# A change to a kernel

A Trainium2 kernel in raw Bass. Each change is traced through the code before it is run; then its result is given, and at the end why.

## The inputs

From the reference program:

~~~python
kernel_name = 'mk_decoder_postln_d2_seqx_r8_3a38f2'
~~~

The reference program's inputs, by name, type and shape:

~~~text
x: float32 [16, 64, 512]
ctx_4096: float32 [16, 64, 512]
mask_1x1xSxS2_ff0: float32 [1, 1, 64, 64]
L0_attn_wq: float32 [4096, 512]
L0_attn_wk: float32 [1024, 512]
L0_attn_wv: float32 [1024, 512]
L0_attn_wo: float32 [512, 4096]
L0_xattn_Wq: float32 [512, 64]
L0_xattn_Wkv: float32 [1024, 64]
L0_xattn_Wout: float32 [64, 512]
L0_xattn_b_out: float32 [64]
L0_xattn_g: float32 [1, 64, 1]
L0_ffn_gate_q: int32 [1792, 512]
L0_ffn_gate_s: float32 [1792, 4]
L0_ffn_up_q: int32 [1792, 512]
L0_ffn_up_s: float32 [1792, 4]
L0_ffn_down_q: int32 [512, 1792]
L0_ffn_down_s: float32 [512, 14]
L1_attn_w_qkv: float32 [512, 6144]
L1_attn_w_o: float32 [4096, 512]
L1_xattn_q_proj_w: float32 [4096, 512]
L1_xattn_k_proj_w: float32 [1024, 512]
L1_xattn_v_proj_w: float32 [1024, 512]
L1_xattn_o_proj_w: float32 [512, 4096]
L1_xattn_q_norm_w: float32 [128]
L1_xattn_k_norm_w: float32 [128]
L1_ffn_W_base: float32 [512, 512]
L1_ffn_b_base: float32 [512]
L1_ffn_W_gate: float32 [8, 512]
L1_ffn_W_thr: float32 [512]
L1_ffn_b_thr: float32 [1]
L1_ffn_A_w: float32 [8, 16, 512]
L1_ffn_B_w: float32 [8, 512, 16]
~~~

## The kernel

This version passes the check below. Parts that the changes do not touch are left out, as marked.

~~~python
from contextlib import ExitStack
import concourse.bass as bass
from concourse import mybir
F32 = mybir.dt.float32
F32R = mybir.dt.float32r
I32 = mybir.dt.int32
ALU = mybir.AluOpType
ACT = mybir.ActivationFunctionType
AX_X = mybir.AxisListType.X
P = 128
B, S, DM = 16, 64, 512
TOK = B * S
NT = TOK // P
KT = DM // P
NKV, G, HD = 8, 4, 128
HALF = TOK // 2
EPS = 1e-5
XH, XD = 8, 64
XW = XH * XD
FI = 1792
FSTEP = 256
NF = FI // FSTEP
E_, R_ = 8, 16
GC = E_ * R_ + E_ + 2
NEG = -1.0e30
def wait(eng, sem, n):
    if isinstance(n, int) and n <= 0:
        return
    eng.wait_ge(sem, n)
def carry_waits(eng, waits_passed):
    eng.sem_inc(waits_passed, 1)
def units(rms):
    q = [("q", g, n) for n in range(2) for g in range(G)]
    if rms:
        return [("kv", 0, n) for n in range(4)] + q
    return [("k", 0, 0), ("k", 0, 1)] + q + [("v", 0, 0), ("v", 0, 1)]
def events(text):
    out = []
    for word in text.split():
        age = word.count("-")
        word = word.rstrip("-")
        out.append((word[:2], int(word[2:]), age))
# ... lines 43 to 55 stand in the diff
    return [e for e in ev if attend or not e[2]]
def later(events, kinds, by):
    out, held = [], []
    for e in events:
        if e[0] in kinds:
            held.append([by, e])
            continue
        out.append(e)
        for h in held:
            h[0] -= 1
        while held and held[0][0] <= 0:
            out.append(held.pop(0)[1])
    return out + [h[1] for h in held]
def program(nc, a):
    with ExitStack() as ctx:
        def sem(name):
            return ctx.enter_context(nc.semaphore(name))
        def keep(name, shape, dt=F32):
            return ctx.enter_context(nc.sbuf_tensor(name, shape, dt))
        X = keep("X", [P, NT * DM])
        xTh = keep("xTh", [P, KT, TOK], F32R)
        xTl = keep("xTl", [P, KT, TOK], F32R)
        cTh = keep("cTh", [P, KT, TOK], F32R)
        cTl = keep("cTl", [P, KT, TOK], F32R)
        ident = keep("ident", [P, P])
        st6 = keep("st6", [P, NT, 6])
        mv = keep("mv", [P, NT, 2])
        var_eps = keep("var_eps", [P, NT])
        rstd = keep("rstd", [P, NT])
        mhalf = keep("mhalf", [P, 32])
        onecol = keep("onecol", [P, 16])
        banks = ctx.enter_context(nc.psum_tensor("banks", [P, 8 * 512], F32))
        pb = [banks[:, i * 512:(i + 1) * 512] for i in range(8)]
        PVB = (pb[5], pb[7])
        def wo_bank(t, tail):
            return pb[3] if tail and t % 2 else pb[6]
        with ExitStack() as sa:
            def sb(name, shape, dt=F32):
                return sa.enter_context(nc.sbuf_tensor(name, shape, dt))
            wh = sb("wh", [P, 6, KT, P], F32R)
            wl = sb("wl", [P, 6, KT, P], F32R)
            q_sb = sb("q_sb", [P, 8, G * S])
            k_sb = sb("k_sb", [P, TOK])
            kst = sb("kst", [P, NT, HD])
            sq = sb("sq", [P, 8, 2 * S])
            raw = sb("raw", [P, 5, 512])
            woh = sb("woh", [P, G, DM], F32R)
            wol = sb("wol", [P, G, DM], F32R)
            vh = sb("vh", [P, NT, HD], F32R)
            vl = sb("vl", [P, NT, HD], F32R)
            pth = sb("pth", [P, G * P], F32R)
            ptl = sb("ptl", [P, G * P], F32R)
            oth = sb("oth", [P, 2, 2 * G, P], F32R)
            otl = sb("otl", [P, 2, 2 * G, P], F32R)
            vst = sb("vst", [P, NT, HD])
            sc_sb = sb("sc_sb", [P, 4, 8, S])
            smax = sb("smax", [P, 4, 8])
            ssum = sb("ssum", [P, 4, 8])
            rs = sb("rs", [P, 4, 8])
            bias = sb("bias", [P, 2, S])
            junk = sb("junk", [P, HD])
            kss = sb("kss", [P, NT])
            kms = sb("kms", [P, NT])
            rk = sb("rk", [P, NT])
            qms = sb("qms", [P, 4, 8])
# ... lines 121 to 126 stand in the diff
            x_wraw = sb("x_wraw", [P, 2, XW])
            x_wh = sb("x_wh", [P, 2, XW], F32R)
            x_wl = sb("x_wl", [P, 2, XW], F32R)
            x_xh = sb("x_xh", [P, DM], F32R)
            x_xl = sb("x_xl", [P, DM], F32R)
            x_craw = sb("x_craw", [P, DM])
            x_ch = sb("x_ch", [P, DM], F32R)
            x_cl = sb("x_cl", [P, DM], F32R)
            x_wv = sb("x_wv", [P, 4, S])
            x_wo = sb("x_wo", [P, 4, S])
            x_woc = sb("x_woc", [P, 4, S])
            x_wos = sb("x_wos", [P, 4])
            x_u = sb("x_u", [64, XH * S])
            x_bg = sb("x_bg", [P, 2])
            x_bc = sb("x_bc", [P, 1])
            x_blk = sb("x_blk", [P, P])
            x_eps = sb("x_eps", [P, 1])
            x_ek = sb("x_ek", [P, 4, 512])
            x_e = sb("x_e", [P, 4, 512])
            x_en = sb("x_en", [P, 4, 512])
            x_ekT = sb("x_ekT", [P, 2, 4, 512])
            x_q = sb("x_q", [P, 2, 4, 512])
            x_ct = sb("x_ct", [P, 2, KT, XD])
            x_knm = sb("x_knm", [P, 8])
            x_kz = sb("x_kz", [P, 8])
            x_krz = sb("x_krz", [P, 8])
            x_qmx = sb("x_qmx", [P, 2, 2 * XH])
            x_qs = sb("x_qs", [P, 2, 2 * XH])
            x_qr = sb("x_qr", [P, 2, 2 * XH])
            x_gt = sb("x_gt", [64, 2, 512])
            x_m = sb("x_m", [P, 4, 2, P])
            x_oc = sb("x_oc", [P, DM])
            x_sq = sb("x_sq", [P, DM])
            x_sd = sb("x_sd", [P, DM])
            x_rd = sb("x_rd", [P, DM])
            x_y = sb("x_y", [P, DM])
            x_r = sb("x_r", [P, DM])
            x_xn = sb("x_xn", [P, DM])
        with ExitStack() as sf:
            def sb(name, shape, dt=F32):
                return sf.enter_context(nc.sbuf_tensor(name, shape, dt))
            f_q = sb("f_q", [P, 3, 1024], I32)
            f_s = sb("f_s", [P, 3, 1024])
            f_sg = sb("f_sg", [P, 2, HALF])
            f_w = sb("f_w", [P, 3, 1024])
            f_wh = sb("f_wh", [P, 3, 1024], F32R)
            f_wl = sb("f_wl", [P, 3, 1024], F32R)
            f_it = sb("f_it", [P, 2, HALF])
            f_ih = sb("f_ih", [P, 2, TOK], F32R)
            f_il = sb("f_il", [P, 2, TOK], F32R)
            f_c = sb("f_c", [P, 2, TOK])
        with ExitStack() as sg:
            def sb(name, shape, dt=F32):
                return sg.enter_context(nc.sbuf_tensor(name, shape, dt))
# ... lines 181 to 202 left out
        def f32(ap):
            return ap.bitcast(F32)
# ... lines 205 to 229 left out
        names = dict(
            proj_done=96, proj_free=96, sc_done=32,
            s_out=32, s_max=32, s_sub=32, exp_done=32, s_sum=32, s_rec=32, p_ready=32,
            t_done=32, pt_hi=32, pt_ready=32,
            pv_done=32, o_hi=64, o_ready=64,
# ... lines 235 to 239 left out
        A = {n: sem(n) for n in names}
# ... lines 241 to 252 left out
        gs = {n: sem("g_" + n) for n in (
            "in0", "in1", "in2", "in3", "hi", "w", "p1", "ev", "hd", "ch", "exp", "z", "zt", "zhi", "zr", "p2", "res", "xb",
# ... lines 255 to 274 left out
        def pe_transpose_tile(pe, name, t, bank, free):
# ... lines 276 to 278 left out
            for k in range(KT):
                last = nc.tensor.transpose(bank[:, k * P:(k + 1) * P], X[:, t * DM + k * P:t * DM + (k + 1) * P],
                                           ident[:, :])
            last.then_inc(xt_done, 1)
        def act_transpose_tile(act, name, t, bank):
            n = 8 * XT_NORMS[name]
            act.wait_ge(xt_done, n + t + 1)
            nc.scalar.activation(xTh[:, :, t * P:(t + 1) * P], bank[:, :].rearrange("p (k n) -> p k n", k=KT),
                                 ACT.Copy).then_inc(xt_hi, 1)
# ... lines 288 to 292 left out
        class Stage:
            def __init__(self, name, index, rms, before, w_in, w_out, bias_in, per_head_bias, scale):
                self.name, self.index, self.rms, self.before = name, index, rms, before
                self.w_in, self.w_out, self.bias_in = w_in, w_out, bias_in
                self.per_head_bias, self.scale = per_head_bias, scale
                self.units = units(rms)
                self.k_c, self.v_c, self.q_c = (0, 1, 2) if rms else (0, 5, 1)
            def unit_read(self, i, u):
                if u < 0:
                    i, u = i - 1, u + 12
                if self.rms:
# ... lines 304 to 308 left out
            def last_unit_of(self, c):
                if self.rms and c < 2:
# ... lines 311 to 314 left out
            def need(self, eng, name, n):
                if isinstance(n, int) and n <= 0:
                    return
                eng.wait_ge(*self.at(name, n))
# ... lines 319 to 327 left out
        def input_quarter(n):
            half, k = n // 2, 2 * (n % 2)
            cols = slice(half * HALF, (half + 1) * HALF)
            stage = (sc_sb[:, 0:2, :, :].rearrange("p a c s -> p (a c s)"), sc_sb[:, 2:4, :, :].rearrange("p a c s -> p (a c s)"),
                     vst[:, :, :].rearrange("p t d -> p (t d)"), kst[:, :, :].rearrange("p t d -> p (t d)"))[n]
            return stage.rearrange("p (k n) -> p k n", k=2), a["xT"][:, k:k + 2, cols]
# ... lines 334 to 336 left out
        def sp_attention(sp, st):
# ... lines 338 to 356 left out
            if st.name == "attn0":
# ... lines 358 to 363 left out
                sp.dma_start(ident[:, :], a["ident"]).then_inc(const_in, 16)
# ... lines 365 to 367 left out
            if st.rms:
# ... lines 369 to 398 left out
        def pe_attention(pe, st):
            def unit(i, u):
# ... lines 401 to 404 left out
                if not (isinstance(i, int) and i == 0 and u < 2):
                    wait(pe, *st.unit_read(i, u - 2))
                bank = pb[u % 2]
                w = lambda k: (wh[:, c, k, :], wl[:, c, k, :])
                if kind != "kv":
                    cols = slice(n * HALF, (n + 1) * HALF)
                    for k in range(KT):
                        if st.name == "attn0" and isinstance(i, int) and u < 2 and k % 2 == 0:
                            pe.wait_ge(x0_ready, 2 * u + k // 2 + 1)
                        last = mm3(bank[:, :], w(k), (xTh[:, k, cols], xTl[:, k, cols]), k == 0, k == KT - 1)
                else:
                    for m in range(2):
                        t = 2 * n + m
                        for k in range(KT):
                            last = mm3(bank[:, 2 * m * HD:2 * (m + 1) * HD],
                                       (cTh[:, k, t * P:(t + 1) * P], cTl[:, k, t * P:(t + 1) * P]),
                                       (wh[:, 0:2, k, :], wl[:, 0:2, k, :]), k == 0, k == KT - 1)
                last.then_inc(A["proj_done"], 1)
            def scores(i, pair):
                wait(pe, *st.unit_read(i, (7 if st.rms else 5) + 4 * (pair // 2)))
                if st.rms:
                    st.need(pe, "kt_ready", 2 * i + 2)
                st.need(pe, "s_out", 4 * i + pair)
                for c in range(2):
                    for m in range(4):
                        col = pair * 2 * P + m * S
                        last = nc.tensor.matmul(pb[2][:, (4 * c + m) * S:(4 * c + m + 1) * S],
                                                q_sb[:, 4 * (pair % 2) + m, c * P:(c + 1) * P], k_sb[:, col:col + S],
                                                start=True, stop=True)
                last.then_inc(A["sc_done"], 1)
            def square_sums(i, j):
                st.need(pe, "q_sq", 8 * i + 2 * j + 2)
                if j == 0:
                    st.need(pe, "kt_ready", 2 * i + 2)
                else:
                    st.need(pe, "ss_out", 4 * i + j)
                for m in range(8):
                    last = nc.tensor.matmul(pb[3][:, m:m + 1], sq[:, m, :], onecol[:, 0:1], start=True, stop=True)
                last.then_inc(A["ss_done"], 1)
            def transpose_k(i, n):
                st.need(pe, "k_nrm", 4 * i + 2 * n + 2)
                if n == 0:
                    st.need(pe, "ss_out", 4 * i)
                else:
                    st.need(pe, "kt_ready", 2 * i + n)
                for m in range(4):
                    last = nc.tensor.transpose(pb[3][:, m * P:(m + 1) * P], kst[:, 4 * n + m, :], ident[:, :])
                last.then_inc(A["kt_done"], 1)
            def transpose_v(i, n):
                if st.name == "attn0" and isinstance(i, int) and i == 0 and n == 0:
                    pe.wait_ge(const_in, 16)
                st.need(pe, "proj_free", 12 * i + 11 + n)
                st.need(pe, "v_ready", 2 * i + n)
# ... lines 458 to 483 stand in the diff
                st.need(pe, "x_added", 8 * i + t - 1 if tail and t else 8 * i + t)
                if tail and t == 1:
                    st.need(pe, *(("ss_out", 32) if st.rms else ("v_ready", 16)))
                bank = wo_bank(t, tail)
                for g in range(G):
                    if t == 0:
                        st.need(pe, "wo_ready", 4 * i + g + 1)
                    rows = 4 * (t % 2) + g
                    last = mm3(bank[:, :], (oth[:, t // 2 % 2, rows, :], otl[:, t // 2 % 2, rows, :]),
                               (woh[:, g, :], wol[:, g, :]), g == 0, g == G - 1)
                last.then_inc(A["wo_done"], 1)
            def run(i, events, tail=False):
                for kind, n, age in events:
                    j = i - age
                    if kind == "U_":
                        unit(j, n)
                    elif kind == "SC":
                        scores(j, n)
                    elif kind == "SQ":
                        square_sums(j, n)
                    elif kind == "KT":
# ... lines 505 to 512 stand in the diff
                        project_out(j, n, tail and age == 1)
            if st.name != "attn0":
                pe.wait_ge(const_set, 2)
                pe.wait_ge(xt_ready, 8 * (2 if st.name == "attn1" else 3))
            if st.rms:
                pe.wait_ge(fs["c"], 4)
            run(0, schedule(st.rms, True, False))
            run(1, schedule(st.rms, True, True))
            with pe.Fori(2, NKV - 1) as i:
                run(i, schedule(st.rms, True, True))
            run(NKV - 1, schedule(st.rms, "last", True))
            for kind, t, age in schedule(st.rms, False, True):
                run(NKV, [(kind, t, age)], True)
                if age == 2:
                    continue
                if st.name == "attn0" and (kind, t) == ("WO", 4):
                    pe_xattn_setup(pe)
                if kind == "WO" and t >= 2 and st.name != "attn0":
                    pe_transpose_tile(pe, st.name, t - 2, pb[t % 2], st.unit_read(NKV, -1))
            if st.name == "xattn1":
                pe.wait_ge(gs["w"], 2)
                for t in range(2):
                    pe_gate(pe, t)
            if st.name != "attn0":
                pe_transpose_tile(pe, st.name, NT - 2, pb[0], st.unit_read(NKV, -1))
            if st.name == "xattn1":
                for t in range(2, 4):
                    pe_gate(pe, t)
            if st.name != "attn0":
                pe_transpose_tile(pe, st.name, NT - 1, pb[1], st.unit_read(NKV, -1))
        def act_attention(act, st):
            def unit(i, u):
                kind, g, n = st.units[u]
                if kind == "kv":
                    for m in range(2):
                        st.need(act, "k_ss", 8 * i + 2 * n + m)
                        wait(act, *st.unit_read(i, u))
                        st.need(act, "k_ms", 4 * (i - 1) + n + 1)
                        nc.scalar.activation(junk[:, :], kst[:, 2 * n + m, :], ACT.Square,
                                             accum_out=kss[:, 2 * n + m:2 * n + m + 1]).then_inc(A["k_ss"], 1)
                    return
                st.need(act, "proj_done", 12 * i + u + 1)
                bank = pb[u % 2]
                if st.rms:
                    st.need(act, "ss_done", 4 * i + 2 * n + g // 2)
                    nc.scalar.activation(sq[:, :, g % 2 * S:(g % 2 + 1) * S],
                                         bank[:, :].rearrange("p (c s) -> p c s", c=8), ACT.Square).then_inc(A["q_sq"], 1)
                if kind == "q":
                    nc.scalar.activation(q_sb[:, :, g * S:(g + 1) * S], bank[:, :].rearrange("p (c s) -> p c s", c=8),
                                         ACT.Copy).then_inc(A["q_free" if st.rms else "proj_free"], 1)
                else:
                    dst = k_sb[:, n * HALF:(n + 1) * HALF] if kind == "k" else \
                        vst[:, 4 * n:4 * n + 4, :].rearrange("p t d -> p (t d)")
                    nc.scalar.activation(dst, bank[:, :], ACT.Copy).then_inc(A["proj_free"], 1)
            def k_scale(i, n):
                st.need(act, "kt_done", 2 * i + n + 1)
                st.need(act, "kf_ready", 1)
                nc.scalar.activation(k_sb[:, n * HALF:(n + 1) * HALF], pb[3][:, :], ACT.Copy,
                                     scale=kfac[:, 0:1]).then_inc(A["kt_ready"], 1)
            def v_high(i, n):
                st.need(act, "vt_done", 2 * i + n + 1)
                nc.scalar.activation(vh[:, 4 * n:4 * n + 4, :], pb[3][:, :].rearrange("p (t d) -> p t d", t=4),
                                     ACT.Copy).then_inc(A["v_hi"], 1)
            def exponentials(i, pair):
                st.need(act, "s_sub", 4 * i + pair + 1)
                nc.scalar.activation(sc_sb[:, pair, :, :], sc_sb[:, pair, :, :], ACT.Exp).then_inc(A["exp_done"], 1)
            def run(i, events):
                for kind, n, age in events:
                    j = i - age
                    if kind == "U_":
                        unit(j, n)
                    elif kind == "KT":
                        k_scale(j, n)
                    elif kind == "VT":
                        v_high(j, n)
                    elif kind == "SC":
# ... lines 589 to 595 stand in the diff
                            nc.scalar.activation(oth[:, n % 2, :, 64 * b:64 * b + 64],
                                                 PVB[b][:, :].rearrange("p (c s) -> p c s", c=8),
                                                 ACT.Copy).then_inc(A["o_hi"], 1)
                    elif kind == "WS":
                        if n == 0:
                            st.need(act, "wo_done", 8 * j)
                        act.wait_ge(ld_o[n], 16 * (NKV * st.index + j + 1))
                        nc.scalar.activation(woh[:, n, :], raw[:, n, :], ACT.Copy).then_inc(A["wo_hi"], 1)
            if st.before:
                act.wait_ge(*stage_end(st.before))
            run(0, later(schedule(st.rms, True, False), ("SC",), 2))
            run(1, later(schedule(st.rms, True, True), ("SC",), 2))
            with act.Fori(2, NKV - 1) as i:
                run(i, later(schedule(st.rms, True, True), ("SC",), 2))
            run(NKV - 1, later(schedule(st.rms, "last", True), ("SC",), 2))
            for kind, t, age in schedule(st.rms, False, True):
                run(NKV, [(kind, t, age)])
                if age == 2:
                    continue
                if st.name == "attn0" and (kind, t) in (("WO", 3), ("WO", 5)):
                    act_xattn_setup(act, int(t == 5))
                if kind == "WO" and t >= 2 and st.name != "attn0":
                    act_transpose_tile(act, st.name, t - 2, pb[t % 2])
            if st.name == "xattn1":
                for t in range(2):
                    act_hidden(act, t)
            if st.name != "attn0":
                act_transpose_tile(act, st.name, NT - 2, pb[0])
            if st.name == "xattn1":
                for t in range(2, 4):
                    act_hidden(act, t)
            if st.name != "attn0":
                act_transpose_tile(act, st.name, NT - 1, pb[1])
        def dve_attention(dve, st):
            def unit(i, u):
                kind, g, n = st.units[u]
                bank = pb[u % 2]
                if kind == "kv":
                    st.need(dve, "proj_done", 12 * i + u + 1)
                    st.need(dve, "v_ready", 2 * (i - 1) + n // 2 + 1)
                    kv = bank[:, :].rearrange("p (t c d) -> p t c d", t=2, c=2)
                    nc.vector.tensor_copy(kst[:, 2 * n:2 * n + 2, :], kv[:, :, 0, :])
                    nc.vector.tensor_copy(vst[:, 2 * n:2 * n + 2, :], kv[:, :, 1, :]).then_inc(A["kv_free"], 1)
            def k_mean_square(i, n):
                st.need(dve, "k_ss", 8 * i + 2 * n + 2)
                nc.vector.tensor_scalar(kms[:, 2 * n:2 * n + 2], kss[:, 2 * n:2 * n + 2], 1.0 / HD, EPS,
                                        ALU.mult, ALU.add).then_inc(A["k_ms"], 1)
            def k_normalise(i, n):
                st.need(dve, "k_rs", 4 * i + n + 1)
                for m in range(2):
                    t = 2 * n + m
                    last = nc.vector.tensor_scalar(kst[:, t, :], kst[:, t, :], rk[:, t:t + 1], None, ALU.mult)
                last.then_inc(A["k_nrm"], 1)
            def v_low(i, n):
                st.need(dve, "v_hi", 2 * i + n + 1)
                nc.vector.tensor_tensor(vl[:, 4 * n:4 * n + 4, :], pb[3][:, :].rearrange("p (t d) -> p t d", t=4),
                                        f32(vh[:, 4 * n:4 * n + 4, :]), ALU.subtract).then_inc(A["v_ready"], 1)
            def q_mean_square(i, j):
                n, c = j // 2, j % 2
                st.need(dve, "ss_done", 4 * i + j + 1)
                st.need(dve, "q_rs", 4 * (i - 1) + j + 1)
                nc.vector.tensor_scalar(qms[:, 2 * n:2 * n + 2, 4 * c:4 * c + 4],
                                        pb[3][:, 0:8].rearrange("p (a m) -> p a m", a=2), 1.0 / HD, EPS,
                                        ALU.mult, ALU.add).then_inc(A["ss_out"], 1)
            def scores(i, pair):
                rows = sc_sb[:, pair, :, :]
                b = bias[:, :, :].rearrange("p c (o s) -> p c o s", o=1).to_broadcast([P, 2, 4, S])
                st.need(dve, "sc_done", 4 * i + pair + 1)
                st.need(dve, "t_done", 4 * (i - 1) + pair + 1)
                if st.per_head_bias:
                    dve.wait_ge(ld_b, 32 * (i + 2))
                else:
                    dve.wait_ge(ld_b, 32 * (1 if st.index == 0 else 10))
                if st.rms:
                    st.need(dve, "q_rs", 4 * i + 2 * (pair // 2) + 2)
                    nc.vector.tensor_tensor(rows, pb[2][:, :].rearrange("p (c s) -> p c s", c=8),
                                            spread_rows(rq[:, pair, :]), ALU.mult).then_inc(A["s_out"], 1)
                    st.need(dve, "s_out", 4 * i + pair + 1)
                    nc.vector.tensor_tensor(by_row(sc_sb, pair), by_row(sc_sb, pair), b, ALU.add).then_inc(A["s_msk"], 1)
                    st.need(dve, "s_msk", 4 * i + pair + 1)
                else:
                    for c in range(2):
                        last = nc.vector.scalar_tensor_tensor(
                            sc_sb[:, pair, 4 * c:4 * c + 4, :],
                            pb[2][:, c * 4 * S:(c + 1) * 4 * S].rearrange("p (t s) -> p t s", t=4), st.scale, b[:, c],
                            ALU.mult, ALU.add)
                    last.then_inc(A["s_out"], 1)
                    st.need(dve, "s_out", 4 * i + pair + 1)
                nc.vector.tensor_reduce(smax[:, pair, :], rows, AX_X, ALU.max).then_inc(A["s_max"], 1)
                st.need(dve, "s_max", 4 * i + pair + 1)
                nc.vector.tensor_tensor(rows, rows, spread_rows(smax[:, pair, :]), ALU.subtract).then_inc(A["s_sub"], 1)
            def sums(i, pair):
                st.need(dve, "exp_done", 4 * i + pair + 1)
# ... lines 689 to 694 stand in the diff
                    if kind == "U_":
                        unit(j, n)
                        if st.rms and 1 <= n < 5:
                            k_mean_square(j, n - 1)
                        if st.rms and 2 <= n < 6:
                            k_normalise(j, n - 2)
                    elif kind == "VT":
                        v_low(j, n)
                    elif kind == "SQ":
                        q_mean_square(j, n)
                    elif kind == "SC":
# ... lines 706 to 714 stand in the diff
                            half = slice(64 * b, 64 * b + 64)
                            st.need(dve, "o_hi", 8 * j + 2 * n + b + 1)
                            nc.vector.tensor_tensor(otl[:, n % 2, :, half],
                                                    PVB[b][:, :].rearrange("p (c s) -> p c s", c=8),
                                                    f32(oth[:, n % 2, :, half]), ALU.subtract).then_inc(A["o_ready"], 1)
                    elif kind == "WO":
                        st.need(dve, "wo_done", 8 * j + n + 1)
                        bank = wo_bank(n, isinstance(i, int) and i == NKV and age == 1)
                        nc.vector.tensor_tensor(xtile(n), bank[:, :], xtile(n), ALU.add).then_inc(A["x_added"], 1)
                    elif kind == "WS":
                        st.need(dve, "wo_hi", 4 * j + n + 1)
                        nc.vector.tensor_tensor(wol[:, n, :], raw[:, n, :], f32(woh[:, n, :]),
                                                ALU.subtract).then_inc(A["wo_ready"], 1)
            def order(project, attend):
                both = []
                for e in schedule(st.rms, project, attend):
                    both.append(e)
                    if e[0] == "SC":
                        both.append(("SU", e[1], e[2]))
                return later(both, ("SU",), 3)
            if st.before:
                dve.wait_ge(*stage_end(st.before))
            else:
                dve.wait_ge(const_in, 16)
            if st.rms:
                dve.wait_ge(const_in, 16 * 2)
                nc.vector.scalar_tensor_tensor(kfac[:, :], norm_w[:, 0:1], HD ** -0.5, norm_w[:, 1:2],
                                               ALU.mult, ALU.mult).then_inc(A["kf_ready"], 1)
                dve.wait_ge(A["kf_ready"], 1)
            run(0, order(True, False))
            if not st.before:
                dve.wait_ge(x_in, 16)
            run(1, order(True, True))
            with dve.Fori(2, NKV - 1) as i:
                run(i, order(True, True))
            run(NKV - 1, order("last", True))
            for kind, t, age in order(False, True):
                run(NKV, [(kind, t, age)])
                if age == 2:
                    continue
                if st.name == "attn0" and (kind, t) in (("WO", 2), ("WO", 5)):
                    dve_xattn_setup(dve, int(t == 5))
                if kind == "WO":
                    st.need(dve, "x_added", 56 + t + 1)
                    dve_norm_stats(dve, st.name, t, xtile(t))
                    if t >= 1:
                        dve_normalise(dve, st.name, t - 1, xtile(t - 1), xtile(t - 1))
                if kind == "WO" and t >= 2 and st.name != "attn0":
                    dve_transpose_tile(dve, st.name, t - 2, pb[t % 2])
            if st.name == "xattn1":
                dve_logits(dve, 0)
            dve_normalise(dve, st.name, NT - 1, xtile(NT - 1), xtile(NT - 1))
            if st.name == "xattn1":
# ... lines 768 to 775 left out
        def pool_attention(pool, st):
# ... lines 777 to 786 left out
            def split_v(i, n):
                st.need(pool, "kv_free", 4 * i + 2 * n + 2)
                st.need(pool, "pv_done", 4 * (i - 1) + 2 * n + 2)
                hi, lo, src = vh[:, 4 * n:4 * n + 4, :], vl[:, 4 * n:4 * n + 4, :], vst[:, 4 * n:4 * n + 4, :]
# ... lines 791 to 794 left out
            def normalise(i, pair):
                st.need(pool, "s_rec", 4 * i + pair + 1)
                rows = sc_sb[:, pair, :, :]
                nc.gpsimd.tensor_tensor(rows, rows, spread_rows(rs[:, pair, :]), ALU.mult).then_inc(A["p_ready"], 1)
# ... lines 799 to 807 left out
            def step(i, before, more):
                if st.rms:
# ... lines 810 to 907 left out
        X_PE = x_order("QT0' K3' KT2' M1'' Q3' KT3' QT1' OUT1'' KT4' XT''' QT2' KT5' Q0 QT3' KT6' VAR'' K0 KT7' "
                     "QT4' Q1 G0' Q2 QT5' M0' KT0 K1 QT6' G1' QT7' KT1 K2 OUT0' ")
# ... lines 910 to 915 left out
        def x_run(eng, order, event, after=None):
# ... lines 917 to 943 left out
        def pe_xattn(pe):
            pe.wait_ge(xs["wsp"], 1)
            pe.wait_ge(xs["u_out"], 1)
            def key_rows(s, q):
# ... lines 948 to 950 left out
                cols = slice(s * P, (s + 1) * P)
                for w_part, c_part in ((x_wh, x_ch), (x_wh, x_cl), (x_wl, x_ch)):
                    for b in range(2):
                        r = slice(64 * b, 64 * b + 64)
                        last = nc.tensor.matmul(XB["k"][b][:, :], w_part[r, 1, cols], c_part[r, :],
                                                start=w_part is x_wh and c_part is x_ch, stop=w_part is x_wl)
                        if w_part is x_wl:
                            last.then_inc(xs["k"], 1)
            def query_rows(s, q):
# ... lines 960 to 965 left out
                cols = slice(s * P, (s + 1) * P)
                for x_part, w_part in ((x_xh, x_wh), (x_xh, x_wl), (x_xl, x_wh)):
                    for b in range(2):
                        r = slice(64 * b, 64 * b + 64)
                        last = nc.tensor.matmul(XB["q"][b][:, :], x_part[r, cols], w_part[r, 0, :],
                                                start=x_part is x_xh and w_part is x_wh, stop=x_part is x_xl)
                        if x_part is x_xl:
                            last.then_inc(xs["q"], 1)
            def event(kind, u, q):
# ... lines 975 to 978 left out
                elif kind == "KT":
                    wait(pe, xs["kexp"], 8 * q + u + 1)
                    wait(pe, xs["ekt"], 8 * q + u)
                    for n in range(4):
                        last = nc.tensor.transpose(XB["kt"][:, n * P:(n + 1) * P], x_ek[:, u % 4, n * P:(n + 1) * P],
                                                   ident[:, :])
                    last.then_inc(xs["kt"], 1)
                elif kind == "QT":
                    wait(pe, xs["qn"], 8 * q + u + 1)
                    wait(pe, xs["qcp"], 8 * q + u)
                    for n in range(4):
                        last = nc.tensor.transpose(XB["qt"][:, n * P:(n + 1) * P], x_en[:, u % 4, n * P:(n + 1) * P],
                                                   ident[:, :])
# ... lines 992 to 1024 left out
                elif kind == "XT":
# ... lines 1026 to 1030 left out
                    for k in range(KT):
                        last = nc.tensor.transpose(XB["gm"][:, k * P:(k + 1) * P], x_xn[:, k * P:(k + 1) * P],
                                                   ident[:, :])
# ... lines 1034 to 1038 left out
        def act_xattn_setup(act, part):
            if part == 0:
                act.wait_ge(xs["w0"], 16)
                nc.scalar.activation(x_wraw[:, 1, :], x_wraw[:, 1, :], ACT.Copy, scale=-1.0).then_inc(xs["wneg"], 1)
                act.wait_ge(xs["wneg"], 1)
                nc.scalar.activation(x_wh[:, :, :], x_wraw[:, :, :], ACT.Copy).then_inc(xs["chi"], 1)
                return
            act.wait_ge(xs["u"], 1)
            for h in range(2):
                last = nc.scalar.activation(
                    x_u[0:64, :].rearrange("p (k c o) -> p k c o", k=4, c=2)[:, :, h, :],
                    pb[h][0:64, 0:4 * S].rearrange("p (k o) -> p k o", k=4), ACT.Copy)
            last.then_inc(xs["u_out"], 1)
            act.wait_ge(xs["cin"], 16)
            nc.scalar.activation(x_ch[:, :], x_craw[:, :], ACT.Copy).then_inc(xs["chi"], 1)
            act.wait_ge(ln_done, 1)
            nc.scalar.activation(x_xh[:, :], xtile(0), ACT.Copy).then_inc(xs["xhi"], 1)
        def act_xattn(act):
            act.wait_ge(xs["bc"], 1)
            def event(kind, u, q):
                b, s = u % 2, u // 2
                if kind == "ch" and not (isinstance(q, int) and q == 0):
                    wait(act, xs["cin"], 16 * (q + 1))
                    wait(act, xs["k"], 8 * q)
                    nc.scalar.activation(x_ch[:, :], x_craw[:, :], ACT.Copy).then_inc(xs["chi"], 1)
                elif kind == "xhi" and not (isinstance(q, int) and q == 0):
                    wait(act, xs["q"], 8 * q)
                    nc.scalar.activation(x_xh[:, :], xtile(q), ACT.Copy).then_inc(xs["xhi"], 1)
# ... lines 1067 to 1072 left out
                elif kind == "qe":
                    rows = slice(2 * (u % 2), 2 * (u % 2) + 2)
                    wait(act, xs["qsub"], 4 * q + u + 1)
                    nc.scalar.activation(x_e[:, rows, :], x_e[:, rows, :], ACT.Exp).then_inc(xs["qexp"], 1)
                elif kind == "kc":
                    wait(act, xs["kt"], 8 * q + u + 1)
                    wait(act, xs["g"], 2 * (q - 1) + b + 1)
                    nc.scalar.activation(x_ekT[:, b, :, s * P:(s + 1) * P],
                                         XB["kt"][:, :].rearrange("p (n d) -> p n d", n=4), ACT.Copy).then_inc(xs["ekt"], 1)
                elif kind == "qc":
                    wait(act, xs["qt"], 8 * q + u + 1)
                    wait(act, xs["out"], 2 * (q - 1) + b + 1)
                    nc.scalar.activation(x_q[:, b, :, s * P:(s + 1) * P],
                                         XB["qt"][:, :].rearrange("p (h n) -> p h n", h=4), ACT.Copy).then_inc(xs["qcp"], 1)
                elif kind == "gt":
                    wait(act, xs["g"], 2 * q + u + 1)
                    wait(act, xs["m"], 2 * (q - 1) + u + 1)
                    nc.scalar.activation(x_gt[0:64, u, :], XB["gm"][0:64, :], ACT.Copy).then_inc(xs["gt"], 1)
# ... lines 1091 to 1106 left out
                elif kind == "xh":
                    wait(act, xt_done, q + 1)
                    cols = slice(q * P, q * P + P) if isinstance(q, int) else bass.ds(q * P, P)
                    nc.scalar.activation(xTh[:, :, cols], XB["gm"][:, :].rearrange("p (k n) -> p k n", k=KT),
                                         ACT.Copy).then_inc(xt_hi, 1)
# ... lines 1112 to 1130 left out
        def dve_xattn(dve):
            def event(kind, u, q):
# ... lines 1133 to 1190 left out
                elif kind == "xl":
                    dve.wait_ge(xt_hi, q + 1)
                    cols = slice(q * P, q * P + P) if isinstance(q, int) else bass.ds(q * P, P)
                    nc.vector.tensor_tensor(xTl[:, :, cols], XB["gm"][:, :].rearrange("p (k n) -> p k n", k=KT),
                                            f32(xTh[:, :, cols]), ALU.subtract).then_inc(xt_ready, 1)
# ... lines 1196 to 1269 left out
        def pe_ffn0(pe, first_half):
            def step(i, units):
                for u in units:
# ... lines 1273 to 1275 left out
                    cols = slice(n * HALF, (n + 1) * HALF)
                    for which in range(2):
                        for k in range(KT):
                            w = f_gate(m, which, k)
                            last = mm3(pb[2 * which + u % 2][:, :], (f_wh[:, m, w], f_wl[:, m, w]),
                                       (xTh[:, k, cols], xTl[:, k, cols]), k == 0, k == KT - 1)
# ... lines 1282 to 1309 left out
        def high_weight(act, i, c):
# ... lines 1311 to 1315 left out
            nc.scalar.activation(f_wh[:, c, :], f_w[:, c, :], ACT.Copy).then_inc(fs["whi"], 1)
        def act_ffn0(act):
# ... lines 1318 to 1321 left out
            def high_hidden(i, u):
# ... lines 1323 to 1325 left out
                nc.scalar.activation(f_ih[:, m, n * HALF:(n + 1) * HALF], f_it[:, u % 2, :],
                                     ACT.Copy).then_inc(fs["ihi"], 1)
# ... lines 1328 to 1399 left out
        def pool_ffn0(pool):
            def low_hidden(i, u):
                n, m = u // 2, u % 2
                cols = slice(n * HALF, (n + 1) * HALF)
                wait(pool, fs["ihi"], 4 * i + u + 1)
                nc.gpsimd.tensor_tensor(f_il[:, m, cols], f_it[:, u % 2, :], f32(f_ih[:, m, cols]),
# ... lines 1406 to 1437 left out
        G_PARTS = [slice(KT * DM, KT * DM + KT * GC), slice(KT * DM + KT * GC, NGW)] + \
# ... lines 1439 to 1459 left out
        def pool_split_ffn1(pool, n):
            cols = G_PARTS[n]
            pool.wait_ge(gs["in0"] if n == 0 else gs["in1"] if n == 1 else gs["in2"], 16)
            nc.gpsimd.tensor_scalar(g_h[:, cols], g_raw[:, cols], 1.0, 0.0, ALU.mult, ALU.add).then_inc(gs["hi"], 1)
            pool.wait_ge(gs["hi"], n + 1)
            nc.gpsimd.tensor_tensor(g_l[:, cols], g_raw[:, cols], f32(g_h[:, cols]),
# ... lines 1466 to 1473 left out
        def dve_ffn1(dve):
# ... lines 1475 to 1501 left out
            def weigh(n):
                rows = slice(4 * n, 4 * n + 4)
                dve.wait_ge(gs["hd"], 4 * n + 4)
                nc.vector.scalar_tensor_tensor(
                    g_z[:, rows, :].rearrange("p t (e r) -> p (t e) r", e=E_),
                    g_hid[:, rows, :].rearrange("p t (e r) -> p (t e) r", e=E_), 2.0,
                    g_wn[:, rows, :].rearrange("p t (e o) -> p (t e) o", o=1).to_broadcast([P, 4 * E_, R_]),
# ... lines 1509 to 1524 left out
            dve.wait_ge(gs["ev"], NT)
# ... lines 1526 to 1536 left out
        def dve_logits(dve, t):
            dve.wait_ge(gs["p1"], t + 1)
            nc.vector.tensor_copy(g_lg[:, t, :], GATE[t % 2][:, E_ * R_:GC]
                                  ).then_inc(gs["ev"], 1)
        def act_hidden(act, t):
            act.wait_ge(gs["ev"], t + 1)
            nc.scalar.activation(g_hid[:, t, :], GATE[t % 2][:, 0:E_ * R_], ACT.Copy).then_inc(gs["hd"], 1)
# ... lines 1544 to 1552 left out
        def pe_ffn1(pe):
# ... lines 1554 to 1564 left out
            def transpose(n):
                pe.wait_ge(gs["z"], n + 1)
                for m in range(4):
                    last = nc.tensor.transpose(pb[6 + n][:, m * P:(m + 1) * P], g_z[:, 4 * n + m, :], ident[:, :])
                last.then_inc(gs["zt"], 1)
# ... lines 1570 to 1590 left out
        def act_ffn1(act):
# ... lines 1592 to 1595 left out
            for n in range(2):
                act.wait_ge(gs["zt"], n + 1)
                nc.scalar.activation(g_zh[:, 4 * n:4 * n + 4, :], pb[6 + n][:, :].rearrange("p (t n) -> p t n", t=4),
                                     ACT.Copy).then_inc(gs["zhi"], 1)
# ... lines 1600 to 1617 left out
        def _(act):
            for n in range(4):
                act.wait_ge(xr_in[n], 16)
                nc.scalar.activation(input_split(xTh, n), input_quarter(n)[0], ACT.Copy).then_inc(x0_hi, 1)
# ... lines 1622 to 1650 left out
def kernel(**inputs):
# ... lines 1652 to 1693 left out
    data = {
# ... lines 1695 to 1699 left out
        "ident": np.eye(P, dtype=np.float32),
# ... lines 1701 to 1732 left out
~~~

## The check

Each version is built for the chip and then run in the instruction-level simulator with its race detector on. The run must end, and the outputs must be finite and agree with the reference within bounds. A version can fail by a data race, a semaphore race, a deadlock, NaN or inf, wrong values, a read of memory that it has not written, or a refusal by the build. The simulator fills memory that was never written with NaN and refuses most reads of bytes that still belong to an earlier tile.

## Change 1, to the kernel above

~~~diff
--- before.py
+++ after.py
@@ -43,13 +43,13 @@
     return out
 def schedule(rms, project, attend):
     if rms:
-        ev = events("U_0 U_1 PT0- WS0- WS1- U_2 PV0- PT1- WS2- WS3- U_3 WO0- PV1- U_4 KT0 PT2- WO1- U_5 KT1 PV2- WO2- SQ0 "
-                    "U_6 PT3- U_7 WO3- SQ1 PV3- SC0 WO4- SC1 U_8 U_9 WO5- SQ2 U_10 U_11 WO6- SQ3 SC2 WO7- SC3")
+        ev = events("U_0 TR2- U_1 PT0- WS0- WS1- U_2 TR3- PV0- PT1- WS2- WS3- U_3 WO0- PV1- U_4 KT0 PT2- WO1- U_5 KT1 PV2- WO2- SQ0 "
+                    "U_6 PT3- U_7 WO3- SQ1 PV3- SC0 WO4- SC1 U_8 U_9 WO5- SQ2 TR0 U_10 U_11 TR1 WO6- SQ3 SC2 WO7- SC3")
     else:
-        ev = events("U_0 VT1- U_1 PT0- WS0- WS1- U_2 PV0- PT1- WS2- WS3- U_3 WO0- PV1- U_4 PT2- WO1- U_5 PV2- WO2- SC0 "
-                    "PT3- WO3- SC1 U_6 PV3- WO4- U_7 WO5- U_8 WO6- U_9 WO7- SC2 U_10 SC3 U_11 VT0")
+        ev = events("U_0 VT1- TR2- U_1 PT0- WS0- WS1- U_2 TR3- PV0- PT1- WS2- WS3- U_3 WO0- PV1- U_4 PT2- WO1- U_5 PV2- WO2- SC0 "
+                    "PT3- WO3- SC1 U_6 PV3- WO4- U_7 WO5- U_8 TR0 WO6- U_9 TR1 WO7- SC2 U_10 SC3 U_11 VT0")
     if not project:
-        return events("WO6-- " + ("" if rms else "VT1- ") + "PT0- WO7-- WS0- WS1- PV0- PT1- WS2- WS3- PV1- PT2- WO0- WO1- "
+        return events("PT0- TR2- PV0- WO6-- " + ("" if rms else "VT1- ") + "PT1- TR3- WO7-- WS0- WS1- PV1- WS2- WS3- WO0- PT2- WO1- "
                       "PV2- WO2- PT3- WO3- PV3- WO4- WO5- WO6- WO7-")
     if project == "last":
         return [e for e in ev if e[0] != "WO" or e[1] < 6]
@@ -121,6 +121,7 @@
             rq = sb("rq", [P, 4, 8])
             norm_w = sb("norm_w", [P, 2])
             kfac = sb("kfac", [P, 1])
+            pt = sb("pt", [P, 2, 512])
         with ExitStack() as sx:
             def sb(name, shape, dt=F32):
                 return sx.enter_context(nc.sbuf_tensor(name, shape, dt))
@@ -458,26 +459,18 @@
                 for m in range(4):
                     last = nc.tensor.transpose(pb[3][:, m * P:(m + 1) * P], vst[:, 4 * n + m, :], ident[:, :])
                 last.then_inc(A["vt_done"], 1)
-            def transpose_probs(i, pair):
-                st.need(pe, "p_ready", 4 * i + pair + 1)
-                st.need(pe, "pt_ready", 4 * i + pair)
-                rows = sc_sb[:, pair, :, :].rearrange("p c s -> p (c s)")
-                for t in range(2):
-                    for c in range(2):
-                        last = nc.tensor.transpose(pb[4][:, (2 * t + c) * P:(2 * t + c + 1) * P],
-                                                   rows[:, (2 * c + t) * P:(2 * c + t + 1) * P], ident[:, :])
-                last.then_inc(A["t_done"], 1)
             def probs_v(i, pair):
                 st.need(pe, "pt_ready", 4 * i + pair + 1)
                 st.need(pe, "v_ready", 2 * i + 1 + pair // 2)
                 st.need(pe, "o_ready", 8 * i + 2 * pair)
+                by_query = [p[:, :].rearrange("p (a c t i) -> p t c a i", a=4, c=2, t=2) for p in (pth, ptl)]
                 for t in range(2):
                     cols = slice(t * G * S, (t + 1) * G * S)
-                    for v_part, p_part in ((vh, pth), (vh, ptl), (vl, pth)):
+                    for v_part, p_part in ((vh, 0), (vh, 1), (vl, 0)):
                         for b in range(2):
                             r = slice(64 * b, 64 * b + 64)
-                            last = nc.tensor.matmul(PVB[b][:, cols], v_part[r, 2 * pair + t, :], p_part[r, cols],
-                                                    start=v_part is vh and p_part is pth, stop=v_part is vl)
+                            last = nc.tensor.matmul(PVB[b][:, cols], v_part[r, 2 * pair + t, :], by_query[p_part][r, t],
+                                                    start=v_part is vh and p_part == 0, stop=v_part is vl)
                 last.then_inc(A["pv_done"], 1)
             def project_out(i, t, tail):
                 st.need(pe, "o_ready", 8 * i + 2 * (t // 2) + 2)
@@ -505,8 +498,6 @@
                         transpose_k(j, n)
                     elif kind == "VT":
                         transpose_v(j, n)
-                    elif kind == "PT":
-                        transpose_probs(j, n)
                     elif kind == "PV":
                         probs_v(j, n)
                     elif kind == "WO":
@@ -589,7 +580,8 @@
                         exponentials(j, n)
                     elif kind == "PT":
                         st.need(act, "t_done", 4 * j + n + 1)
-                        nc.scalar.activation(pth[:, :], pb[4][:, :], ACT.Copy).then_inc(A["pt_hi"], 1)
+                        st.need(act, "pv_done", 4 * j + n)
+                        nc.scalar.activation(pth[:, :], pt[:, n % 2, :], ACT.Copy).then_inc(A["pt_hi"], 1)
                     elif kind == "PV":
                         st.need(act, "pv_done", 4 * j + n + 1)
                         for b in range(2):
@@ -689,6 +681,16 @@
                 nc.vector.tensor_reduce(ssum[:, pair, :], sc_sb[:, pair, :, :], AX_X, ALU.add).then_inc(A["s_sum"], 1)
                 st.need(dve, "s_sum", 4 * i + pair + 1)
                 nc.vector.reciprocal(rs[:, pair, :], ssum[:, pair, :]).then_inc(A["s_rec"], 1)
+            def transpose_probs(i, pair):
+                st.need(dve, "p_ready", 4 * i + pair + 1)
+                st.need(dve, "pt_ready", 4 * i + pair - 1)
+                rows = sc_sb[:, pair, :, :].rearrange("p c s -> p (c s)").rearrange("p (ct bk i) -> p bk ct i", bk=4, i=32)
+                for bk in range(4):
+                    for q in range(4):
+                        last = nc.vector.transpose(
+                            pt[32 * bk:32 * bk + 32, pair % 2, q * P:(q + 1) * P].rearrange("p (ct i) -> p ct i", i=32),
+                            rows[32 * q:32 * q + 32, bk])
+                last.then_inc(A["t_done"], 1)
             def run(i, events):
                 for kind, n, age in events:
                     j = i - age
@@ -706,9 +708,11 @@
                         scores(j, n)
                     elif kind == "SU":
                         sums(j, n)
+                    elif kind == "TR":
+                        transpose_probs(j, n)
                     elif kind == "PT":
                         st.need(dve, "pt_hi", 4 * j + n + 1)
-                        nc.vector.tensor_tensor(ptl[:, :], pb[4][:, :], f32(pth[:, :]),
+                        nc.vector.tensor_tensor(ptl[:, :], pt[:, n % 2, :], f32(pth[:, :]),
                                                 ALU.subtract).then_inc(A["pt_ready"], 1)
                     elif kind == "PV":
                         for b in range(2):
~~~

### Trace

1. The diff, hunk by hunk.
 - `schedule`: adds events `TR0`, `TR1` (age 0) and `TR2-`, `TR3-` (age 1) to both main strings. The tail string is reordered to `PT0- TR2- PV0- WO6-- ...`.
 - Buffers: adds `pt` `[P, 2, 512]` F32 in `sa`, in SBUF.
 - PE: removes `transpose_probs` and its waits on `p_ready` and `pt_ready`, so `pb[4]` loses that use. `probs_v` now reads `pth`/`ptl` through a `p t c a i` view. The `PT` branch is dropped.
 - ACT, `PT`: adds a wait on `pv_done` and reads `pt[:, n % 2, :]`.
 - DVE: adds `transpose_probs` with 16 block transposes, waits on `p_ready` and `pt_ready`, and an increment of `t_done`.
 - DVE `run`: adds a `TR` branch, and `PT` subtracts from `pt` instead of `pb[4]`.

2. Space for `pt`: 2 × 512 × 4 = 4096 bytes per partition.
 - Outer buffers: five of 16384 plus 1024 bytes of small ones, 82944.
 - `sa` before the change: 114412, so 197356 in all. With `pt` the total is 201452.
 - The usable size is about 208 KiB, 212992 bytes, so it fits.
 - Does `pt` overlap early writes to `x_` buffers in the attn0 tail? `sx` adds up to 110592 bytes, and `pt` starts no earlier than 114412 inside the same region. It lies past `sx`. The `sg` sizes are left out.

3. Index mapping of the block transposes. The input view `(ct bk i)` with bk=4, i=32 gives ct=4.
 - Block (bk, q) writes `pt[32bk+i', q*128 + ct*32 + j]` from `rows[32q+j, ct*128 + bk*32 + i']`.
 - The old PE transpose put `rows[x, (2c+t)*128 + p]` at column `(2t+c)*128 + x`.
 - The new view `(a c t i)` puts query x = 32a+i at column `a*128 + c*64 + t*32 + i`, which is ct = 2c+t.
 - `by_query[..][r, t]` walks c, a, i, giving 2×4×32 = 256 columns in the old order c*128+x. The values agree.

4. Operand legality. The Trainium skill's VectorE page states that a DVE transpose works on independent 32×32 blocks with SBUF output, and each instruction here is 32 partitions by four such blocks. There is one SBUF input per instruction, so the two-input quadrant hang does not arise. All dtypes stay F32 until the ACT copy to `pth` in F32R. A multi-dimensional moving operand against a flat 256-column output also appears in the `kv` projection, with `wh[:, 0:2, k, :]`.

5. Overwriting `pth` and `ptl`. Could ACT overwrite `pth` while PE still multiplies the previous pair? ACT now has `st.need(act, "pv_done", 4 * j + n)`. For pair n that is the completion of pair n-1, so PE has finished. DVE writes `ptl` only after `pt_hi`, which follows that wait. Both are ordered.

6. Overwriting `pt`. Slot `pair % 2` was last read by `PT` of pair-2, by ACT and then DVE. `st.need(dve, "pt_ready", 4 * i + pair - 1)` asks for exactly that many completed pairs. For example, pair 2 of head 0 asks for 1, meaning pair 0 done. As a hazard guard the number is right. What remains is whether that count can be reached where the wait stands.

7. Who increments `pt_ready`? The only printed increment is in the DVE branch `elif kind == "PT":`, `ALU.subtract).then_inc(A["pt_ready"], 1)`. The table gives `pt_ready=32`, which is 8 heads × 4 pairs, one per `PT`, so no second producer fits the count. The wait in `TR` is on the same engine, DVE, so position in the DVE program decides.

8. DVE order in `run(0, order(True, False))`, attn0, non-rms. The filter drops aged events, leaving `... SC0 SC1 U_6 U_7 U_8 TR0 U_9 TR1 SC2 U_10 SC3 U_11 VT0`.
 - `SU0` is held for three events: SC1, U_6, U_7. It is released before U_8. `SU1` is released after U_8. Both precede `TR0`, so `s_rec` for pairs 0 and 1 is issued in time for the Pool `normalise`.
 - `TR0` needs `pt_ready` -1 and `TR1` needs 0. Where `need` sees `n <= 0` it emits no wait.
 - `SU2` is released after U_11 and `SU3` at the end. `pt_ready` is still 0 after this trip, because `PT` events are all aged.

9. DVE order in `run(1, order(True, True))`. The non-rms string begins `U_0 VT1- TR2- U_1 PT0- WS0- ...`, and `later` moves only `SU`.
 - `U_0` does nothing on DVE for a non-kv unit, and `VT1-` runs `v_low(0, 1)`.
 - `TR2-` calls `transpose_probs(0, 2)`. It waits for `p_ready` 3, then for `pt_ready` at 4*0 + 2 - 1 = 1.
 - `pt_ready` is 0. Its first increment is the `PT0-` event for head 0, two events later on the same DVE queue.

10. Can anything release that wait? DVE's instructions stand in program order, and a wait holds everything behind it. ACT may run its own `PT0`: `t_done` is 2, at least 1, and `pv_done` 0 needs no wait, so `pt_hi` reaches 1. No other engine can perform the DVE subtract. PE then stands at `probs_v(0, 0)` for `pt_ready` 1. The cycle is DVE waiting on itself.

11. Is the offset from `st.at` able to rescue it? Its body is left out. Attn0 is the stage with no predecessor, and PE uses the same `need` with `pt_ready` at `4 * i + pair + 1` to mean pair done, so count 1 means pair 0 of head 0 done.

12. The other trips. The rms string `U_0 TR2- U_1 PT0-` has the same order, and a middle trip i asks for 4(i-1)+1 when only 4(i-1) is reached. `TR3-` asks for 4j+2 and stands before `PT1-`, another instance. Only the tail string puts `PT0-` before `TR2-` and `PT1-` before `TR3-`.

13. Weighing. Values, space and buffer-reuse hazards close in steps 2 to 6. The self-wait at `TR2-` in the second trip of attn0 occurs on every schedule and before any output is written. The forecast is a deadlock, with DVE halted on `pt_ready >= 1` and PE, ACT and Pool stalling behind it.

Verdict before the run: it deadlocks (chance of passing: 3 in 100).

### Result

The version deadlocked.

~~~text
DeadlockException: Deadlock detected!
simulate(): machine quiescent with 19 timeline(s) still parked — deadlock:
  core 0 I-10316: parked on SemWait { wait: SyncWait { sync_type: semaphore, id: 131, ant_name: Some("pt_ready"), wait_mode: sem_ge_imm, wait_value: Some(1), wait_reg: None }, receive_overhead_ns: 7 }
  core 0 I-15066: parked on SemWait { wait: SyncWait { sync_type: semaphore, id: 138, ant_name: Some("wo_ready"), wait_mode: sem_ge_reg, wait_value: None, wait_reg: Some("SP_tmp_92") }, receive_overhead_ns: 0 }
  core 0 I-15212: parked on SemWait { wait: SyncWait { sync_type: semaphore, id: 158, ant_name: Some("ld_w0"), wait_mode: sem_ge_reg, wait_value: None, wait_reg: Some("Pool_tmp_14009") }, receive_overhead_ns: 8 }
[cut]
~~~

## Trying a fix

Steps 9 to 12 found it. I-10316 is parked on `pt_ready` with `wait_value: Some(1)`, the 4*0 + 2 - 1 of `TR2-`, which stands before the `PT0-` that supplies count 1 on the same DVE queue. `TR3-` before `PT1-` is the same slip; both main strings need the tail's order.

~~~diff
--- before.py
+++ after.py
@@ -44,8 +44,8 @@
 def schedule(rms, project, attend):
     if rms:
-        ev = events("U_0 TR2- U_1 PT0- WS0- WS1- U_2 TR3- PV0- PT1- WS2- WS3- U_3 WO0- PV1- U_4 KT0 PT2- WO1- U_5 KT1 PV2- WO2- SQ0 "
+        ev = events("U_0 U_1 PT0- TR2- WS0- WS1- U_2 PV0- PT1- TR3- WS2- WS3- U_3 WO0- PV1- U_4 KT0 PT2- WO1- U_5 KT1 PV2- WO2- SQ0 "
                     "U_6 PT3- U_7 WO3- SQ1 PV3- SC0 WO4- SC1 U_8 U_9 WO5- SQ2 TR0 U_10 U_11 TR1 WO6- SQ3 SC2 WO7- SC3")
     else:
-        ev = events("U_0 VT1- TR2- U_1 PT0- WS0- WS1- U_2 TR3- PV0- PT1- WS2- WS3- U_3 WO0- PV1- U_4 PT2- WO1- U_5 PV2- WO2- SC0 "
+        ev = events("U_0 VT1- U_1 PT0- TR2- WS0- WS1- U_2 PV0- PT1- TR3- WS2- WS3- U_3 WO0- PV1- U_4 PT2- WO1- U_5 PV2- WO2- SC0 "
                     "PT3- WO3- SC1 U_6 PV3- WO4- U_7 WO5- U_8 TR0 WO6- U_9 TR1 WO7- SC2 U_10 SC3 U_11 VT0")
     if not project:
~~~

`TR2-` now finds the count that `PT0-` gives, and `TR3-` the one of `PT1-`; both still precede `PT2-` and `PT3-`, which read their slots. `TR0` and `TR1` ask for `PT2-` and `PT3-` of the same trip, already passed. No buffer or count changes. The risk left is the hidden Pool order behind `p_ready`, now needed earlier by DVE, and the unprinted `sg` buffers that may share bytes with `pt`. A pass is likely. Chance of passing: 77 in 100.

The patched version passed the check.

The run confirms the order `PT0- TR2-` and `PT1- TR3-`; a chip run was not made. The patch cures the fault and adds no order that the wait did not already ask for, since each `TR` needed that `PT` anyway. Four `pt` slots, with the slot index and the count of the wait changed to match, should also clear this wait, at 4096 bytes more; that was not run. The first cause assigns I-10316 to `TR2-`, but the message names no engine, and PE's `probs_v(0, 0)` also waits for 1. The risks named for Pool and `sg` were guesses at left-out lines.

## Why change 1 failed

The rule comes from the code: an engine that alone raises a semaphore must not wait for a count that its own later instructions supply. Before the change the transposes stood on PE, so their `pt_ready` wait was met by another engine, DVE. A chip would be harmed too: the Trainium skill's TensorE page calls the VectorE queue strict FIFO, and its hang page lists unsatisfiable semaphore waits as a cause.

The trace in hindsight. The verdict before the run was right. Steps 7 to 10 decided it and hold. The recounts of steps 2 and 12 agree: 82944, 114412 and 201452 bytes; 110592 for `sx`; 4(i-1)+1 asked against 4(i-1) reached; 4j+2 for `TR3-`. Step 11 rested on the unseen body of `st.at`; the value of 1 in the message fits its reading. Step 2 left the `sg` sizes open; the patched version keeps `pt` and passes, so no clash that the check can see arises. Steps 3, 5 and 6, on values and buffer reuse, could be tested only once the deadlock was gone, and the pass agrees with them.

To carry over. When work moves to another engine, list each wait that moves with it and check that the increments it counts are neither issued later on that same engine nor dependent on a later instruction of it, in the first trip that has the aged events as well as in the steady loop.
